# A change to a kernel

A Trainium2 kernel in raw Bass. Each change is traced through the code before it is run; then its result is given, and at the end why.

## The inputs

From the reference program:

~~~python
kernel_name = 'mk_conv_preact_d2_conv_nchw128_r2_3a5c0e'
~~~

The reference program's inputs, by name, type and shape:

~~~text
x: float32 [8, 64, 80, 80]
L0_conv_w_off: float32 [18, 64, 3, 3]
L0_conv_b_off: float32 [18]
L0_conv_w_conv: float32 [64, 64, 3, 3]
L0_conv_b_conv: float32 [64]
L1_conv_gamma: float32 [64]
L1_conv_beta: float32 [64]
L1_conv_w1: float32 [128, 64]
L1_conv_b1: float32 [128]
L1_conv_w2: float32 [64, 128]
L1_conv_b2: float32 [64]
~~~

## The kernel

This version passes the check below. Parts that the changes do not touch are left out, as marked.

~~~python
import itertools
from contextlib import ExitStack
import numpy as np
import concourse.bass as bass
from concourse import mybir
F32 = mybir.dt.float32
BF16 = mybir.dt.bfloat16
F16 = mybir.dt.float16
I32 = mybir.dt.int32
ALU = mybir.AluOpType
ACT = mybir.ActivationFunctionType
AX = mybir.AxisListType
N_IMG, C, H, W = 8, 64, 80, 80
PAIRS = N_IMG // 2
PX = H * W
P = 2 * C
# ... lines 17 to 19 left out
WP = W + 2
HP = H + 2
BAND = 8
BANDS = H // BAND
LAST = PAIRS * BANDS
BPX = BAND * W
TILES = BPX // 128
NT = BANDS * TILES
ROWS = 4
CPX = ROWS * W
# ... lines 30 to 32 left out
IMG_ENTRIES = W + PX
X0 = W + 1
SEG = 16
SPR = W // SEG
SLOTS = P // SEG
NSEG = H * SPR
AHEAD = 64
# ... lines 40 to 42 left out
PIECE = PX // PIECES
PART = 4
LN_SHIFT = 2.0 ** 30
XBUFS = PAIRS
RING = 3
# ... lines 48 to 57 left out
def constants():
# ... lines 59 to 65 left out
    for j in range(4):
        for dy in range(3):
            for part in (0, C):
                sel[part + PART * (3 * j + dy):part + PART * (3 * j + dy) + 3, dy, j] = 1.0
# ... lines 70 to 86 left out
    first = h[:, None] * W + np.arange(SPR) * SEG
    put("place", np.stack([first, 0 * first, first, first % W], 2).reshape(H, -1))
    q = np.arange(PAIRS)
    put("entry", np.stack([q * PX, q, 0 * q, 0 * q]))
# ... lines 91 to 95 left out
class Chain:
    def __init__(self, eng, sem):
        self.eng, self.sem, self.n = eng, sem, 0
    def link(self, ins):
        ins.then_inc(self.sem, 1)
# ... lines 101 to 108 stand in the diff
SPECIAL_STEPS = ((30, 31, 32, 33, 34), (41, 42, 44, 45, 46), (50, 51, 53, 55, 56))
TAIL = 26
FFN_SLOT = {40: 26, 41: 27, 42: 28, 44: 29, 45: 30, 47: 31, 49: 32, 51: 33, 54: 34, 55: 35, 57: 36, 58: 37, 60: 38, 61: 39}
LIST = 2560
# ... lines 113 to 130 stand in the diff
def sums_bands(s):
    return (s - D_LAG,) if D_LAG <= s < D_LAG + LAST else ()
def difference_bands(s):
    i = s + 1 - D_LAG
    if s < LAST - 1:
        return (i,) if i >= 0 else ()
    return tuple(k for k in ((i, i + 1) if s == LAST - 1 else (i + 1,)) if k < LAST)
def ffn_bands(s):
    if s < LAST:
        return sums_bands(s)
    return (FFN_SLOT[s],) if s in FFN_SLOT else ()
def inside_all(i):
    return i if 0 <= i < LAST else None
def program(nc, x_d, x_rows_d, w_off_d, b_off_d, w_conv_d, b_conv_d, gamma_d, beta_d, w1_d, b1_d, w2_d, b2_d, const_d, tables, sums, kmap_d, list_i_d, list_f_d, out_d):
    with ExitStack() as ctx:
        def sb(name, shape, dt=F32):
            return ctx.enter_context(nc.sbuf_tensor(name, shape, dt))
        def sem(name):
            return ctx.enter_context(nc.semaphore(name))
        cst = sb("cst", [P, N_CONST])
        def const(name, rows=P):
            a, b = _COLS[name]
            return cst[0:rows, a:b]
        off_lhs = sb("off_lhs", [P, P])
        selz_h = sb("selz_h", [P, 12], F16)
        b_off_raw = sb("b_off_raw", [P, 2 * TAPS])
        conv_lhs = sb("conv_lhs", [P, 2, TAPS, C], F16)
        conv_scale = sb("conv_scale", [P, 4])
        ident_h = sb("ident_h", [P, P], F16)
# ... lines 160 to 167 left out
        x_all = sb("x_all", [P, X0 + PAIRS * PX + 2 * W])
        xb = [x_all[:, q * PX:(q + 1) * PX + X0 + 2 * W] for q in range(PAIRS)]
# ... lines 170 to 173 left out
        hid = sb("hid", [P, 2, 2, CPX])
        tok = sb("tok", [P, 2, TILES, 2, C])
        zband = sb("zband", [P, 2, BAND, WP], F16)
        zmoved = sb("zmoved", [P, (ZRING * BAND + 2) * W], F16)
        zeros_h = sb("zeros_h", [P, W], F16)
        zero_rows = sb("zero_rows", [W, C])
# ... lines 180 to 182 left out
        wsplit = sb("wsplit", [P, TILES, 2, 2, C], F16)
        wring = sb("wring", [P, 2, RING * BAND + 2, WP], F16)
        xd = sb("xd", [P, 42, 42])
        up = sb("up", [P, BAND, 42])
        hsum = sb("hsum", [P, BAND * (W // 2)])
        s_band = sb("s_band", [P, BPX], BF16)
        q_band = sb("q_band", [P, BPX], BF16)
        raw = xb[PAIRS - 1]
# ... lines 191 to 200 left out
        zfull = raw[:, ZFULL:ZFULL + HP * W // 2].bitcast(F16)
# ... lines 202 to 218 left out
        place = sb("place", [H, SPR, 4], F16)
# ... lines 220 to 246 left out
        hots = [t.bitcast(F16)[:, 0:SPR * NSEG].rearrange("p (s n) -> p s n", n=NSEG)
# ... lines 248 to 257 left out
        e_tail = wring[:].rearrange("p i h w -> p (i h w)").bitcast(F32)[:, 0:2 * BPX].rearrange("p (u n) -> p u n", u=2)
        hid_w = hid[:].rearrange("p k i n -> p (k i n)")
        spread_in, spread_out = hid_w[:, 0:2 * P], hid_w[:, 2 * P:4 * P]
# ... lines 261 to 266 stand in the diff
            return d_band[:, 1] if i < BANDS and i % 2 else g_band[:, :]
        def sums_bank(i):
            return CONV if i < BANDS and i % 2 else TWO
# ... lines 270 to 279 left out
        def y_stored(i):
            sem = (y_tail if in_tail(i) else y_out)[i % 2]
            return sem, sum(in_tail(k) == in_tail(i) for k in range(i % 2, i, 2))
# ... lines 283 to 288 left out
        def band_of(buf, b):
            return buf[:, X0 + b * BPX:X0 + (b + 1) * BPX]
        def chunk_of(buf, b, k):
            return buf[:, X0 + (2 * b + k) * CPX:X0 + (2 * b + k + 1) * CPX]
        ps = ctx.enter_context(nc.psum_tensor("ps", [P, 8, 512], F32))
        flat = ps[:, :, :].rearrange("p b n -> p (b n)")
        TURN, CONV, TWO, FFN, SMALL = 0, 2, 4, 6, 7
        c_in = sem("c_in"); w_off_in = sem("w_off_in"); w_in = sem("w_in")
        setup_dve = sem("setup_dve"); setup_pe = sem("setup_pe"); off_ok = sem("off_ok"); spread_ok = sem("spread_ok"); ws_ok = sem("ws_ok"); shifts_ok = sem("shifts_ok"); ready = sem("ready")
        pool_zero = sem("pool_zero"); table_zero = sem("table_zero")
        x_in = [[sem(f"x_in{j}{k}") for k in range(PIECES)] for j in range(XBUFS)]
        dve = sem("dve"); act_own = sem("act_own")
        grp_in = sem("grp_in"); grp_out = sem("grp_out"); grp_in_a = sem("grp_in_a"); grp_out_a = sem("grp_out_a")
        ln_in = sem("ln_in"); ln_out = sem("ln_out"); ln_in_a = sem("ln_in_a"); ln_out_a = sem("ln_out_a")
        norm_a = sem("norm_a"); norm_b = sem("norm_b"); gain_ok = sem("gain_ok"); gain_ps = sem("gain_ps"); bias_ok = sem("bias_ok")
        g_ok = sem("g_ok")
        z_ps = sem("z_ps"); z_high = sem("z_high"); z_sb = sem("z_sb")
        t_ps = sem("t_ps"); tok_ok = sem("tok_ok")
        tok_out = [sem(f"tok_out{k}") for k in range(2)]
        z_shift = [sem(f"z_shift{k}") for k in range(2)]
        off_ps = sem("off_ps"); pos_ok = sem("pos_ok"); idx_ok = sem("idx_ok")
        gat_in = [sem(f"gat_in{k}") for k in range(2)]
        corners_ok = sem("corners_ok"); high_ok = sem("high_ok"); wtok_ok = sem("wtok_ok")
        w_ps = sem("w_ps"); w_sb = sem("w_sb")
        conv_ps = sem("conv_ps"); x1_ok = sem("x1_ok")
        d_ok = sem("d_ok"); pool_own = sem("pool_own"); xd_ok = sem("xd_ok"); feat_ok = sem("feat_ok"); e_ok = sem("e_ok")
        m_ps = sem("m_ps"); m_sb = sem("m_sb")
        m_out = [sem(f"m_out{k}") for k in range(2)]
        maps_in = sem("maps_in")
        sm_pe = sem("sm_pe"); sm_dve = sem("sm_dve")
        lst_ok = sem("lst_ok"); kmap_ok = sem("kmap_ok"); kmap_out = sem("kmap_out"); counts_in = sem("counts_in")
        r_act = sem("r_act"); r_dve = sem("r_dve"); r_pe = sem("r_pe"); r_own = sem("r_own"); ln_r = sem("ln_r"); cur_ok = sem("cur_ok")
        list_out = sem("list_out"); list_in = sem("list_in"); place_in = sem("place_in")
        r_done = sem("r_done"); y_fix = sem("y_fix"); pair_done = sem("pair_done")
        h_ps = sem("h_ps"); h_sb = sem("h_sb"); f_ps = sem("f_ps")
        y_ok = sem("y_ok")
        y_tail = [sem(f"y_tail{k}") for k in range(2)]
        y_out = [sem(f"y_out{k}") for k in range(2)]
# ... lines 327 to 334 left out
        def _(sp):
            sp.dma_start(cst[:, :], const_d).then_inc(c_in, 16)
            def load_x_piece(q, k):
                sp.dma_start(xb[q][:, X0 + k * PIECE:X0 + (k + 1) * PIECE], x_d[q][:, k * PIECE:(k + 1) * PIECE])\
# ... lines 339 to 351 left out
                    if v is not None:
                        sp.dma_start(vec[half * C:(half + 1) * C, k:k + 1],
                                     v.rearrange("(c a) -> c a", a=1)).then_inc(w_in, 16)
# ... lines 355 to 368 stand in the diff
                for im in range(2):
                    for dy in range(2):
                        first = im * IMG_ENTRIES + W - dy * W + b * BPX
                        sp.dma_start(tables[q][first:first + BPX, dy * C:(dy + 1) * C].rearrange("(t p) c -> p t c", p=P),
                                     tokens_of(i).rearrange("p (t i c) -> p t i c", t=TILES, i=2)[:, :, im, :]).then_inc(tok_out[i % 2], 16)
            def shift_taps(i):
                b, u = i % BANDS, i % 2
                at = 1 + BAND * (b % ZRING)
                if i < WHOLE:
                    sp.wait_ge(z_sb, AHEAD + i + 1)
                    if i >= BANDS:
# ... lines 380 to 386 stand in the diff
                    copies.append((1 + BAND * ZRING, 0, 1))
                if b % ZRING == ZRING - 1:
                    copies.append((0, BAND - 1, 1))
                sp.wait_ge(z_sb, AHEAD + i + 1)
                sp.wait_ge(off_ps, AHEAD + (i if b == 0 else i - 1))
# ... lines 392 to 398 stand in the diff
                    sp.dma_start(zmoved[0:P - 16, (at + BAND) * W:(at + BAND + 1) * W], zeros_h[0:P - 16, :]).then_inc(z_shift[u], 16)
            def store_sums(i):
                q, b = divmod(i, BANDS)
# ... lines 402 to 406 left out
            def store_y(i):
# ... lines 408 to 410 left out
                sp.dma_start(out_d[:, q * PX + b * BPX:q * PX + (b + 1) * BPX], y_of(i)).then_inc(y_stored(i)[0], 16)
            def load_maps(q):
                for u in range(2):
                    sp.wait_ge(m_out[u], AHEAD + 16 * 3 * pair_rows(q, u))
                if q == 2:
                    sp.wait_ge(wtok_ok, AHEAD + LAST)
                if q == 3:
                    sp.wait_ge(off_ps, AHEAD + LAST)
                for kind in range(3):
                    sp.dma_start(all_maps[q][:, kind], sums[kind].rearrange("i (h w) -> h i w", w=W)).then_inc(maps_in, 16)
                sp.dma_start(below[0:H - 1], sums[1][:, W:PX].rearrange("i (h w) -> h i w", w=W)).then_inc(maps_in, 16)
            def store_counts(q):
                sp.wait_ge(kmap_ok, q + 1)
                sp.dma_start(kmap_d[q * PX:(q + 1) * PX].rearrange("(h w) i -> h (w i)", w=W), kmap_px[:].rearrange("p w i -> p (w i)")).then_inc(kmap_out, 16)
            def store_list(q):
                done = SLOTS if q < PAIRS - 1 else 0
                sp.wait_ge(lst_ok, q + 1)
                sp.wait_ge(list_out, 16 * 2 * (q + 1))
                base = sp.value_load(runs[0:1, 1:2], min_val=0, max_val=LIST - NSEG)
                sp.dma_start(list_i_d[0, :, bass.ds(base, NSEG - done)], list_i[q][0:2, done:NSEG]).then_inc(list_out, 16)
                sp.dma_start(list_f_d[0, :, bass.ds(base, NSEG - done)], list_f[q][2:4, done:NSEG]).then_inc(list_out, 16)
            def load_counts(q):
                sp.wait_ge(lst_ok, q + 1)
                sp.wait_ge(kmap_out, 16 * (q + 1))
                for slot in range(SLOTS):
                    at = sp.value_load(lst[0:1, slot:slot + 1], min_val=0, max_val=PAIRS * PX - SEG)
                    sp.dma_start(counts_b[slot * SEG:(slot + 1) * SEG, :], kmap_d[bass.ds(at, SEG), :]).then_inc(counts_in, 16)
            def store_special(q):
# ... lines 439 to 441 left out
                for slot in range(SLOTS):
                    at = sp.value_load(lst[0:1, slot:slot + 1], min_val=0, max_val=PAIRS * PX - SEG)
                    sp.dma_start(out_d[:, bass.ds(at, SEG)], y_sp[:, slot * SEG:(slot + 1) * SEG]).then_inc(y_fix, 16)
            def all_lists():
                sp.wait_ge(wtok_ok, AHEAD + LAST)
                sp.wait_ge(list_out, 16 * 2 * (PAIRS + 1))
                sp.wait_ge(kmap_out, 16 * PAIRS)
                sp.dma_start(lists, list_i_d).then_inc(list_in, 16)
                sp.wait_ge(list_in, 16)
                rounds = sp.value_load(runs[0:1, 0:1], min_val=1, max_val=NSEG // SLOTS * PAIRS)
                with sp.Fori(0, rounds) as i:
                    for slot in range(SLOTS):
                        at = sp.value_load(lists[0:1, 0, bass.ds(i * SLOTS + slot, 1)], min_val=0, max_val=PAIRS * PX - SEG)
                        if slot == 0:
                            sp.wait_ge(r_done, i + (AHEAD + PAIRS - 1))
                            sp.dma_start(place_b[:], list_f_d[:, :, bass.ds(i * SLOTS, SLOTS)].broadcast_to([P, 2, SLOTS]))\
                              .then_inc(place_in, 16)
                        sp.dma_start(counts_b[slot * SEG:(slot + 1) * SEG, :], kmap_d[bass.ds(at, SEG), :]).then_inc(counts_in, 16)
            def map_steps(s):
# ... lines 461 to 467 left out
                if q is not None:
                    if q < PAIRS - 1:
                        load_counts(q)
# ... lines 471 to 477 stand in the diff
                    sp.wait_ge(off_ps, AHEAD + WHOLE)
                    load_x(3)
# ... lines 480 to 497 stand in the diff
                if s > LAST:
                    for i in sums_bands(s - 1):
                        store_sums(i)
                map_steps(s)
                if s > LAST:
# ... lines 503 to 508 left out
        def _(pool):
            for counter in (d_ok, z_ps, t_ps, wtok_ok, z_sb, z_high, tok_ok, w_sb, w_ps, x1_ok, m_ps, m_sb, feat_ok, h_sb, f_ps, y_ok, e_ok,
                            r_done, conv_ps, off_ps, *tok_out, *m_out, *z_shift, *y_out, *y_tail):
                pool.sem_inc(counter, AHEAD)
# ... lines 513 to 520 stand in the diff
            nc.gpsimd.memset(x_all[:, X0 + PAIRS * PX:], 0.0).then_inc(pool_zero, 1)
            for k in range(PIECES):
                pool.dma_start(xb[1][:, X0 + k * PIECE:X0 + (k + 1) * PIECE], x_d[1][:, k * PIECE:(k + 1) * PIECE]).then_inc(x_in[1][k], 16)
            own = Chain(pool, pool_own)
            def downsample(i):
# ... lines 526 to 528 left out
                img = band_of(xb[q], b).rearrange("p (n b) -> p n b", b=2)
                own.link(nc.gpsimd.tensor_tensor(hsum[:, :], img[:, :, 0], img[:, :, 1], ALU.add))
                hs = hsum[:, :].rearrange("p (h a w) -> p h a w", a=2, w=W // 2)
                rows = xd[:, b * (BAND // 2) + 1:(b + 1) * (BAND // 2) + 1, :]
                own.link(nc.gpsimd.tensor_tensor(rows[:, :, 1:41], hs[:, :, 0, :], hs[:, :, 1, :], ALU.add))
                ins = nc.gpsimd.tensor_copy(rows[:, :, 0:42:41], rows[:, :, 1:41:39])
# ... lines 535 to 547 left out
            for n in range(LAST):
                q, b, u = n // BANDS, n % BANDS, n % 2
                if b == 0 and q > 0:
                    pool.wait_ge(table_zero, 16 * 4 * (PAIRS - 1))
# ... lines 552 to 556 left out
                for t in range(TILES):
                    for im in range(2):
                        pool.indirect_dma_start(gat[:, u, t, im, :], None, (tables[q] if q > 0 else x_rows_d)[:, :],
# ... lines 560 to 562 left out
            for s in range(LAST, END_SLOT):
                downsamples(s)
        @block.scalar
        def _(act):
# ... lines 567 to 573 stand in the diff
                nc.scalar.activation(dst, mid, ACT.Exp, scale=-0.5).then_inc(taken, 1)
            def normalised(i):
                q, b = divmod(i, BANDS)
                act.wait_ge(norm_a, q + 1)
                before = i - 1 if i < BANDS else i
                act.wait_ge(z_ps, AHEAD + before)
                if i >= BANDS:
                    act.wait_ge(t_ps, AHEAD + i - BANDS)
                nc.scalar.activation(normal_of(i), band_of(xb[q], b), ACT.Identity,
                                     bias=sa[:, 8:9], scale=sa[:, 7:8]).then_inc(g_ok, 1)
            def tokens(i):
                act.wait_ge(t_ps, AHEAD + i - BANDS + 1)
                act.wait_ge(tok_out[i % 2], AHEAD + 16 * 4 * ((i - BANDS) // 2))
                nc.scalar.activation(tokens_of(i), flat[:, TURN * 512:TURN * 512 + BPX],
                                     ACT.Copy).then_inc(tok_ok, 1)
            def shift_tap(i):
# ... lines 590 to 596 stand in the diff
            def shifts_times_sums(n):
                act.wait_ge(spread_ok, 3)
                act.wait_ge(ws_ok, n // (BANDS // 2) + 1)
                act.wait_ge(corners_ok, n)
                for t in range(TILES):
                    for im in range(2):
                        at = 2 * (n * TILES + t) + im
                        ins = nc.scalar.activation(shifts[:, t, im, :], shift_of[:, im, :], ACT.Identity, scale=wsum[:, at:at + 1])
# ... lines 605 to 613 stand in the diff
                act.wait_ge(corners_ok, n + 1)
                act.wait_ge(w_ps, AHEAD + n)
                nc.scalar.activation(wsplit[:, :, :, 0, :].rearrange("p t i c -> p (t i) c"),
                                     gat[:, u].rearrange("p t i (k c) -> p (t i) k c", k=2)[:, :, 0, 0:C],
                                     ACT.Copy).then_inc(high_ok, 1)
# ... lines 619 to 625 stand in the diff
                image = flat[:, TURN * 512:TURN * 512 + BPX].bitcast(F16).rearrange("p (i h w) -> p i h w", i=2, w=W)
                if n % RING == 0 and b > 0:
                    nc.scalar.activation(wring[:, :, 0, 1:1 + W], wring[:, :, RING * BAND, 1:1 + W], ACT.Copy)
                    nc.scalar.activation(wring[:, :, RING * BAND + 1, 1:1 + W], image[:, :, 0, :], ACT.Copy)
                nc.scalar.activation(wring[:, :, at:at + BAND, 1:1 + W], image, ACT.Copy).then_inc(w_sb, 1)
            def features(i):
                q, b = divmod(i, BANDS)
                u, sv = i % 2, svs[:, q % 2]
                src = band_of(xb[q], b)
# ... lines 635 to 642 left out
            def pixel_sums(i, k):
# ... lines 644 to 646 left out
                nc.scalar.activation(m_band[:, k * CPX:(k + 1) * CPX], ps[0:96, SMALL, 0:CPX], ACT.Copy).then_inc(m_sb, 1)
            def tail_sums(i):
                bank = CONV
                act.wait_ge(m_ps, AHEAD + 2 * i + 2)
                if i == TAIL + 1:
                    for u in range(2):
                        act.wait_ge(tok_out[u], AHEAD + 16 * 4 * ((LAST - BANDS) // 2))
                else:
                    act.wait_ge(m_out[i % 2], AHEAD + 16 * 3 * (i // 2))
                nc.scalar.activation(sums_of(i).rearrange("p (k n) -> p k n", k=2), ps[0:96, bank:bank + 2, 0:CPX], ACT.Copy).then_inc(m_sb, 2)
            def relu(i, k):
# ... lines 658 to 661 left out
                for im in range(2):
                    ins = nc.scalar.activation(hid[:, k, im, :], ps[:, hidden_bank(i, k) + im, 0:CPX], ACT.Relu, bias=b1_gain[:, q % 2, im:im + 1])
                ins.then_inc(h_sb, 1)
            def own_term(i):
# ... lines 666 to 671 left out
                if in_tail(i):
                    act.wait_ge(conv_ps, AHEAD + 2 * LAST)
                nc.scalar.activation(y_of(i), band_of(xb[q], b), ACT.Identity,
                                     bias=sv[:, 24:25], scale=sv[:, 23:24]).then_inc(e_ok, 1)
            def patches(batch, at, scale, bias):
                for slot in range(SLOTS):
                    ins = nc.scalar.activation(patch[:, slot], x_all[:, bass.ds(at[slot] + X0 - W - 1, 3 * W)].rearrange(
                        "p (r w) -> p r w", w=W)[:, :, 0:SEG + 2], ACT.Identity, bias=bias, scale=scale)
                ins.then_inc(r_act, 1)
                for slot in range(SLOTS):
                    nc.scalar.activation(x_sp[:, slot * SEG:(slot + 1) * SEG], x_all[:, bass.ds(at[slot] + X0, SEG)],
# ... lines 683 to 697 left out
            def relu_special(batch):
                act.wait_ge(r_pe, batch * 4 + 3)
                for im in range(2):
                    ins = nc.scalar.activation(hid_sp[:, im, :], ps[:, TURN + im, 0:P], ACT.Relu, bias=b1)
# ... lines 702 to 708 stand in the diff
            def all_special():
                act.wait_ge(list_in, 16)
                act.wait_ge(lst_ok, PAIRS)
                for i in range(LAST - 4, LAST):
# ... lines 713 to 715 left out
                with act.Fori(0, rounds) as i:
                    batch = i + (PAIRS - 1)
                    q = act.value_load(lists[0:1, 1, bass.ds(i * SLOTS, 1)], min_val=0, max_val=PAIRS - 1)
                    at = [act.value_load(lists[0:1, 0, bass.ds(i * SLOTS + slot, 1)], min_val=0, max_val=PAIRS * PX - SEG)
# ... lines 720 to 738 left out
            def special_squares(s):
                q = pair_at(SPECIAL_STEPS, s)
                if q is not None:
                    act.wait_ge(list_out, 16 * 2 * (q + 2))
                    squares(q)
            rsqrt_seed(sa[:, 4:5], sa[:, 5:6], sa[:, 6:7], ln_in_a, ln_out_a, 1)
            for s in range(FIRST_SLOT, LAST):
                n, a, a1 = inside_all(s), table_bands(s), table_bands(s + 1)
                norm, norm_in = pair_at(NORM_STEPS, s), NORM_IN_SLOT.get(s)
# ... lines 748 to 755 left out
                if n is not None:
                    high_part(n)
                for m in sums_bands(s):
# ... lines 759 to 768 stand in the diff
                        shift_tap(i - 1)
                if s == SPREAD_SLOT:
                    spread_scales()
                if s == BANDS - A_LEAD:
                    shift_tap(BANDS - 1)
                for m in sums_bands(s):
                    pixel_sums(m, 1)
                if norm is not None:
# ... lines 777 to 786 stand in the diff
                    exponents(pair_at(SPECIAL_STEPS, s, 1))
                if norm is not None:
                    seed(norm, 1)
                for i in sums_bands(s + 1):
# ... lines 791 to 800 stand in the diff
                    first_patches(pair_at(MAPS_STEPS, s, 5))
            for s in range(LAST, END_SLOT):
                f, norm = ffn_bands(s), pair_at(NORM_STEPS, s)
                if pair_at(SPECIAL_STEPS, s, 3) is not None:
                    relu_special(pair_at(SPECIAL_STEPS, s, 3))
                if s == LAST:
# ... lines 807 to 834 left out
        def _(v):
# ... lines 836 to 843 left out
            def next_stats(q, first, end):
                for n in range(first, end):
                    v.wait_ge(x_in[q][(n * STAT) // PIECE], 16)
                    ins = nc.vector.bn_stats(stats_a[:, n * 6:(n + 1) * 6], xb[q][:, X0 + n * STAT:X0 + (n + 1) * STAT])
# ... lines 848 to 869 left out
            def setup_offsets():
# ... lines 871 to 873 left out
                for im in range(2):
                    a = slice(im * C, (im + 1) * C)
                    for part in range(2):
                        columns = off_lhs[a, part * C:part * C + 12 * PART].rearrange("p (j a b) -> p j a b", j=4, b=PART)
# ... lines 878 to 896 left out
            def late_setup():
# ... lines 898 to 912 left out
                link(nc.vector.tensor_tensor(conv_lhs[:, 1].rearrange("p t c -> p (t c)"), turned,
                                             conv_lhs[:, 0].rearrange("p t c -> p (t c)"), ALU.subtract))
                link(nc.vector.tensor_copy(w1_dup[:, :], ps[:, 3, 0:P]))
# ... lines 916 to 922 stand in the diff
                b = i % BANDS
                t0 = b % (BANDS // 2) * TILES
                v.wait_ge(off_ps, AHEAD + i + 1)
# ... lines 926 to 932 left out
            def indices(q, half):
# ... lines 934 to 945 left out
                for im in range(2):
                    link(nc.vector.tensor_scalar(idx_i[:, t0:t0 + HALF_NT, im], ent[:].rearrange("p (t i) -> p t i", i=2)[:, :, im],
                                                 float(im * IMG_ENTRIES + W), None, ALU.add))
                for dx in range(2):
                    for dy in range(2):
                        ins = nc.vector.tensor_tensor(wgt[:, 2 * t0:2 * (t0 + HALF_NT), 2 * dx + dy], tent[:, dx, :, 0], tent[:, dy, :, 1],
                                                      ALU.mult)
                        if dx + dy < 2:
# ... lines 954 to 986 left out
            def residual(n):
# ... lines 988 to 991 left out
                xs = band_of(xb[q % XBUFS], b).rearrange("p (k n) -> p k n", k=2)
                nc.vector.scalar_tensor_tensor(out=xs, in0=ps[:, CONV:CONV + 2, 0:CPX], scalar=conv_scale[:, 2:3], in1=xs,
                                               op0=ALU.mult, op1=ALU.add).then_inc(x1_ok, 1)
            def measure(n):
                q, b = n // BANDS, n % BANDS
                x = xb[q % XBUFS]
# ... lines 998 to 1031 left out
            def difference(i):
# ... lines 1033 to 1035 left out
                half = b * (BAND // 2)
                for a in range(2):
                    link(nc.vector.scalar_tensor_tensor(
                        out=upr[:, :, a, :], in0=xd[:, half + 1:half + 1 + BAND // 2, :], scalar=3.0,
                        in1=xd[:, half + 2 * a:half + 2 * a + BAND // 2, :], op0=ALU.mult, op1=ALU.add))
# ... lines 1041 to 1046 left out
                nc.vector.scalar_tensor_tensor(out=d, in0=d, scalar=-1.0 / 64,
                                               in1=band_of(xb[q], b), op0=ALU.mult, op1=ALU.add).then_inc(d_ok, 1)
            def output(i, k):
# ... lines 1050 to 1052 left out
                y = y_of(i)[:, k * CPX:(k + 1) * CPX]
                nc.vector.tensor_tensor(y, ps[:, FFN, 0:CPX], y, ALU.add).then_inc(y_ok, 1)
# ... lines 1055 to 1123 left out
            def masks(px, col, link):
                link(nc.vector.tensor_scalar(inside[:, 0], px, float(W), None, ALU.is_ge))
                link(nc.vector.tensor_scalar(inside[:, 1], px, float(PX - W), None, ALU.is_lt))
# ... lines 1127 to 1146 left out
            def products(batch, gain, link):
# ... lines 1148 to 1153 left out
                for n, dx in ((2, 0), (3, SEG + 1)):
                    edge = patch[:, :, :, dx]
# ... lines 1156 to 1182 left out
            def ranks(batch, link):
# ... lines 1184 to 1187 left out
                low = const("lower")
                for im in range(2):
                    link(nc.vector.tensor_tensor(cmp[:, 1, im].rearrange("p a b -> p (a b)"),
                                                 cmp[:, 1, im].rearrange("p a b -> p (a b)"), low, ALU.mult))
# ... lines 1192 to 1273 left out
            for s in range(FIRST_SLOT, LAST):
                n, a, r = inside_all(s), table_bands(s), inside_all(s - 2)
                norm, norm_in = pair_at(NORM_STEPS, s), NORM_IN_SLOT.get(s)
# ... lines 1277 to 1285 stand in the diff
                    link(weighted(n, 0))
                    link(weighted(n, 1))
                if s > 0:
# ... lines 1289 to 1308 left out
                for i in difference_bands(s):
                    both_differences(i)
                if norm is not None:
# ... lines 1312 to 1318 stand in the diff
                if r is not None:
                    measure(r)
                    if r % BANDS == BANDS - 1:
                        norm_begin(r // BANDS)
                if pair_at(SPECIAL_STEPS, s, 1) is not None:
                    ranks(pair_at(SPECIAL_STEPS, s, 1), link)
# ... lines 1325 to 1334 stand in the diff
                if s + 1 in NORM_IN_SLOT:
                    input_norm_begin(NORM_IN_SLOT[s + 1])
            for s in range(LAST, END_SLOT):
                f, norm = ffn_bands(s - 1) if s > LAST else (), pair_at(NORM_STEPS, s)
                if s == LAST:
                    residual(LAST - 2)
                    measure(LAST - 2)
# ... lines 1342 to 1353 left out
                if s == LAST:
                    residual(LAST - 1)
                    measure(LAST - 1)
# ... lines 1357 to 1367 left out
        def _(pe):
# ... lines 1369 to 1400 left out
            def partial_sums(i):
                bank = sums_bank(i)
                pe.wait_ge(g_ok, i + 1)
                take(bank)
                for k in range(2):
                    ins = nc.tensor.matmul(ps[:, bank + k, 0:CPX], off_lhs[:, :], normal_of(i)[:, k * CPX:(k + 1) * CPX],
                                           start=True, stop=True)
                ins.then_inc(z_ps, 1)
                read[bank] = (z_sb, AHEAD + i + 1)
            def tokens(i):
                pe.wait_ge(g_ok, i + 1)
                take(TURN)
                for t in range(TILES):
                    ins = nc.tensor.transpose(ps[:, TURN + t // 4, (t % 4) * P:(t % 4 + 1) * P], normal_of(i)[:, t * P:(t + 1) * P], ident)
                ins.then_inc(t_ps, 1)
                read[TURN] = (tok_ok, AHEAD + i - BANDS + 1)
            def offsets(i):
                b = i % BANDS
                if i == 0:
                    pe.wait_ge(ready, 1)
                for u in range(2):
                    pe.wait_ge(z_shift[u], AHEAD + 16 * shifts_before(i + 1 if b == BANDS - 1 else i + 2, u))
                take(FFN)
                moved, top = (zfull, b * BAND) if i < WHOLE else (zmoved, b % ZRING * BAND)
                for n in range(TILES):
                    for dy in range(3):
                        at = (top + dy) * W + n * P
                        ins = nc.tensor.matmul(ps[:, FFN, 4 * n:4 * n + 4], moved[:, at:at + P], selz_h[:, 4 * dy:4 * dy + 4],
# ... lines 1429 to 1431 left out
            def turn_back(n):
                pe.wait_ge(wtok_ok, AHEAD + n + 1)
                take(TURN)
                for im in range(2):
                    for t in range(TILES):
                        k = im * TILES + t
                        ins = nc.tensor.transpose(flat[:, TURN * 512 + k * C:TURN * 512 + (k + 1) * C].bitcast(F16),
# ... lines 1439 to 1441 left out
            def convolve(n, k):
                b = n % BANDS
                first = 1 + BAND * (n % RING) + k * ROWS
# ... lines 1445 to 1451 left out
                for a in range(2):
                    for t in order:
                        dy, dx = t // 3, t % 3
                        lo = 1 if b == 0 and k == 0 and dy == 0 else 0
                        hi = ROWS - 1 if b == BANDS - 1 and k == 1 and dy == 2 else ROWS
                        for im in range(2):
                            ins = nc.tensor.matmul(ps[im * C:(im + 1) * C, CONV + k, lo * W:hi * W], conv_lhs[:, a, t, :],
                                                   wring[:, im, first - 1 + dy + lo:first - 1 + dy + hi, dx:dx + W],
                                                   start=(a == 0 and t == order[0]), stop=(a == 1 and t == order[-1]))
                ins.then_inc(conv_ps, 1)
            def hidden(i, k):
# ... lines 1463 to 1467 left out
                for im in range(2):
                    a = slice(im * C, (im + 1) * C)
                    ins = nc.tensor.matmul(ps[:, TWO + im, 0:CPX], w1_gain[a, q % 2, :], chunk_of(xb[q], b, k)[a, :], start=True, stop=True)
                ins.then_inc(h_ps, 1)
                read[TWO] = (h_sb, AHEAD + 2 * i + k + 1)
            def second(i, k):
                pe.wait_ge(h_sb, AHEAD + 2 * i + k + 1)
                take(FFN)
                for im in range(2):
                    ins = nc.tensor.matmul(ps[im * C:(im + 1) * C, FFN, 0:CPX], w2_lhs[:, :], hid[:, k, im, :], start=True, stop=True)
                ins.then_inc(f_ps, 1)
                read[FFN] = (y_ok, AHEAD + 2 * i + k + 1)
            def pixel_sums(i, k):
# ... lines 1481 to 1483 left out
                part = slice(k * CPX, (k + 1) * CPX)
                nc.tensor.matmul(ps[0:32, SMALL, 0:CPX], const("blk"), difference_of(i)[:, part], start=True, stop=True)
                for j in range(2):
                    nc.tensor.matmul(ps[32:64, SMALL, 0:CPX], hash_lhs[:, j, :], s_band[:, part], start=(j == 0), stop=(j == 1))
                nc.tensor.matmul(ps[64:96, SMALL, 0:CPX], blk_bf[:, :], q_band[:, part], start=True, stop=True).then_inc(m_ps, 1)
                read[SMALL] = (m_sb, AHEAD + 2 * i + k + 1)
            def tail_sums(i):
# ... lines 1491 to 1494 left out
                for k in range(2):
                    part = slice(k * CPX, (k + 1) * CPX)
                    nc.tensor.matmul(ps[0:32, bank + k, 0:CPX], const("blk"), difference_of(i)[:, part], start=True, stop=True)
                    for j in range(2):
                        nc.tensor.matmul(ps[32:64, bank + k, 0:CPX], hash_lhs[:, j, :], s_in[:, part], start=(j == 0), stop=(j == 1))
                    nc.tensor.matmul(ps[64:96, bank + k, 0:CPX], blk_bf[:, :], q_in[:, part], start=True, stop=True).then_inc(m_ps, 1)
# ... lines 1501 to 1573 left out
            def after_first(s):
# ... lines 1575 to 1577 left out
                if s in NORM_IN_SLOT:
                    q = NORM_IN_SLOT[s]
# ... lines 1580 to 1613 left out
                nc.tensor.matmul(ps[:, SMALL, 0:2 * P], const("one").broadcast_to([P, P]), spread_in, start=True, stop=True).then_inc(spread_ok, 1)
                read[SMALL] = (spread_ok, 3)
            group_mean(sa, grp_in_a, grp_out_a, 1, ln_in_a, 1)
            pe.wait_ge(off_ok, 1)
# ... lines 1618 to 1624 stand in the diff
                    pixel_sums(m, 0)
                if c1 is not None:
                    convolve(c1, 1)
                after_first(s)
# ... lines 1629 to 1640 stand in the diff
                if n is not None:
                    turn_back(n)
                for m in sums_bands(s):
# ... lines 1644 to 1652 stand in the diff
            for s in range(LAST, END_SLOT):
                if s == LAST:
                    convolve(LAST - 2, 1)
                    hidden(TAIL, 0)
                    pixel_sums(TAIL, 0)
                    convolve(LAST - 1, 0)
                    convolve(LAST - 1, 1)
                    read[CONV] = (x1_ok, AHEAD + LAST)
# ... lines 1661 to 1677 left out
def first_rows(x):
    rows = np.zeros((2, IMG_ENTRIES, 2, C), np.float32)
    for im in range(2):
        pixels = x[im].reshape(C, PX).transpose(1, 0)
        rows[im, W:, 0, :] = pixels
        rows[im, :PX, 1, :] = pixels
    return rows.reshape(2 * IMG_ENTRIES, ENTRY)
def kernel(**inputs):
# ... lines 1686 to 1689 left out
    for name in _INS:
        a = np.ascontiguousarray(inputs[name])
        if name == "x":
            a = a.reshape(PAIRS, P, PX)
# ... lines 1694 to 1700 left out
    args.append({q: nc.dram_tensor(f"table{q}", (2 * IMG_ENTRIES, ENTRY), F32).ap() for q in range(1, PAIRS)})
    args.append(nc.dram_tensor("sums", (3, 2, PX), F32).ap())
    args.append(nc.dram_tensor("kmap_d", (PAIRS * PX, 2), F32).ap())
    args.append(nc.dram_tensor("list_i_d", (1, 2, LIST), I32).ap())
    args.append(nc.dram_tensor("list_f_d", (1, 2, LIST), F32).ap())
    out = nc.dram_tensor("y", (P, PAIRS * PX), F32, kind="ExternalOutput").ap()
# ... lines 1707 to 1709 left out
~~~

## The check

Each version is built for the chip and then run in the instruction-level simulator with its race detector on. The run must end, and the outputs must be finite and agree with the reference within bounds. A version can fail by a data race, a semaphore race, a deadlock, NaN or inf, wrong values, a read of memory that it has not written, or a refusal by the build. The simulator fills memory that was never written with NaN and refuses most reads of bytes that still belong to an earlier tile.

## Change 1, to the kernel above

~~~diff
--- before.py
+++ after.py
@@ -101,8 +101,8 @@
         self.n += 1
         self.eng.wait_ge(self.sem, self.n)
 A_LEAD, D_LAG = 12, 14
-NORM_IN_SLOT = {-1: 1, BANDS - 3: 2, 2 * BANDS - 3: 3}
-STATS_SLOT = {-3: (1, 0, 8), -2: (1, 8, 16), 3: (2, 0, 4), 4: (2, 4, 8), 5: (2, 8, 16), 13: (3, 0, 4), 14: (3, 4, 8), 15: (3, 8, 16)}
+NORM_IN_SLOT = {-3: 1, BANDS - 3: 2, 2 * BANDS - 3: 3}
+STATS_SLOT = {-8: (1, 0, 3), -7: (1, 3, 6), -6: (1, 6, 10), -5: (1, 10, 13), -4: (1, 13, 16), 3: (2, 0, 4), 4: (2, 4, 8), 5: (2, 8, 16), 13: (3, 0, 4), 14: (3, 4, 8), 15: (3, 8, 16)}
 FIRST_SLOT, END_SLOT = -14, 63
 NORM_STEPS = ((12, 13), (22, 23), (32, 33), (41, 42))
 MAPS_STEPS = ((24, 25, 26, 27, 28, 29), (34, 35, 36, 37, 38, 39), (44, 45, 46, 47, 48, 49), (55, 57, 58, 60, 61, 62))
@@ -113,18 +113,16 @@
 SHIFTS = [3 + 3 * (b % ZRING == 0 and b > 0) + 3 * (b % ZRING == ZRING - 1) + (b == 0) + (b == BANDS - 1) for b in range(BANDS)]
 WHOLE = 2 * BANDS
 ZFULL = 3000
-SPREAD_SLOT = -4
+SPREAD_SLOT, LATE_SLOT = -4, -2
 def shifts_before(i, u):
     return sum(SHIFTS[k % BANDS] if k >= WHOLE else 3 for k in range(i) if k % 2 == u)
 def table_bands(s):
     i = s + A_LEAD
-    if s < 2:
-        return {0: (10, 11), 1: (12, 13)}.get(s, (i,) if 0 <= i < BANDS else ())
-    return (i,) if i < LAST else ()
+    return (i,) if 0 <= i < LAST else ()
 def offset_bands(s):
     i = s + A_LEAD - 2
-    if s < 3:
-        return {-1: (8, 9), 1: (10,), 2: (11, 12)}.get(s, (i - 1,) if 0 <= i - 1 < 8 else ())
+    if s < 0:
+        return (8, 9) if s == -1 else (i - 1,) if i > 0 else ()
     return (i,) if i < LAST else ()
 def pair_at(steps, s, step=0):
     return next((q for q, slots in enumerate(steps) if slots[step] == s), None)
@@ -261,6 +259,9 @@
         scale_of, shift_of = (spread_out[:, k * P:(k + 1) * P].rearrange("p (i c) -> p i c", i=2) for k in range(2))
         wsum = hid_w[:, 4 * P:4 * P + 2 * NT]
         shifts = e_band[:, 0, :].rearrange("p (t i c) -> p t i c", t=TILES, i=2)
+        z_first = xb[2][:, X0:X0 + BANDS * BAND * WP // 2].bitcast(F16).rearrange("p (b h w) -> p b h w", b=BANDS, w=WP)
+        def zband_of(i):
+            return z_first[:, i] if i < BANDS else zband[:, i % 2]
         def tokens_of(i):
             return tok[:, i % 2].rearrange("p t i c -> p (t i c)")
         def normal_of(i):
@@ -355,14 +356,15 @@
             sp.dma_start(vec[:, 3:4], b1_d.rearrange("(c a) -> c a", a=1)).then_inc(w_in, 16)
             sp.dma_start(w2_raw[:, :], w2_d).then_inc(w_in, 16)
             sp.dma_start(b_off_raw[:, :], b_off_d.rearrange("(a n) -> a n", a=1).broadcast_to([P, 2 * TAPS])).then_inc(w_in, 16)
-            sp.wait_ge(pool_zero, 5)
-            for d in (list_i_d.bitcast(F32), list_f_d):
-                sp.dma_start(d.rearrange("o a (p c) -> (o a p) c", c=C), zero_rows[:, :]).then_inc(list_out, 16)
-            for q in range(1, PAIRS):
-                for im in range(2):
-                    a = im * IMG_ENTRIES
-                    sp.dma_start(tables[q][a:a + W, 0:C], zero_rows[:, :]).then_inc(table_zero, 16)
-                    sp.dma_start(tables[q][a + PX:a + PX + W, C:2 * C], zero_rows[:, :]).then_inc(table_zero, 16)
+            sp.wait_ge(pool_zero, 6)
+            def zero_rows_out():
+                for d in (list_i_d.bitcast(F32), list_f_d):
+                    sp.dma_start(d.rearrange("o a (p c) -> (o a p) c", c=C), zero_rows[:, :]).then_inc(list_out, 16)
+                for q in range(1, PAIRS):
+                    for im in range(2):
+                        a = im * IMG_ENTRIES
+                        sp.dma_start(tables[q][a:a + W, 0:C], zero_rows[:, :]).then_inc(table_zero, 16)
+                        sp.dma_start(tables[q][a + PX:a + PX + W, C:2 * C], zero_rows[:, :]).then_inc(table_zero, 16)
             def store_tokens(i):
                 q, b = divmod(i, BANDS)
                 sp.wait_ge(tok_ok, AHEAD + i - BANDS + 1)
@@ -380,7 +382,7 @@
                         sp.wait_ge(off_ps, AHEAD + BANDS)
                     for dx in range(2 if i < BANDS else 3):
                         sp.dma_start(zfull[dx:P - 16:PART, (1 + b * BAND) * W:(1 + (b + 1) * BAND) * W].rearrange("p (h w) -> p h w", w=W),
-                                     zband[dx:P - 16:PART, u, :, dx:dx + W]).then_inc(z_shift[u], 16)
+                                     zband_of(i)[dx:P - 16:PART, :, dx:dx + W]).then_inc(z_shift[u], 16)
                     return
                 copies = [(at, 0, BAND)]
                 if b % ZRING == 0 and b > 0:
@@ -392,7 +394,7 @@
                 for to, first, rows in copies:
                     for dx in range(3):
                         sp.dma_start(zmoved[dx:P - 16:PART, to * W:(to + rows) * W].rearrange("p (h w) -> p h w", w=W),
-                                     zband[dx:P - 16:PART, u, first:first + rows, dx:dx + W]).then_inc(z_shift[u], 16)
+                                     zband_of(i)[dx:P - 16:PART, first:first + rows, dx:dx + W]).then_inc(z_shift[u], 16)
                 if b == 0:
                     sp.dma_start(zmoved[0:P - 16, 0:W], zeros_h[0:P - 16, :]).then_inc(z_shift[u], 16)
                 if b == BANDS - 1:
@@ -471,7 +473,11 @@
                     store_list(q)
             for s in range(FIRST_SLOT, LAST):
                 a = table_bands(s)
+                if s == BANDS - A_LEAD:
+                    zero_rows_out()
                 if s == 1:
+                    for u in range(2):
+                        sp.wait_ge(z_shift[u], AHEAD + 16 * shifts_before(BANDS, u))
                     load_x(2)
                 if s == BANDS:
                     sp.wait_ge(ready, 3)
@@ -480,18 +486,15 @@
                 map_steps(s)
                 if a and a[0] >= WHOLE and a[0] % BANDS == 1:
                     shift_taps(a[0] - 1)
-                for i in a[0:1]:
+                for i in a:
                     if i >= BANDS:
                         store_tokens(i)
                 for m in sums_bands(s):
                     store_sums(m)
                     store_y(m)
-                for i in a[0:1]:
+                for i in a:
                     if i < WHOLE or i % BANDS > 0:
                         shift_taps(i)
-                for i in a[1:]:
-                    store_tokens(i)
-                    shift_taps(i)
                 if pair_at(SPECIAL_STEPS, s, 4) is not None:
                     store_special(pair_at(SPECIAL_STEPS, s, 4))
             for s in range(LAST, END_SLOT):
@@ -513,8 +516,9 @@
             nc.gpsimd.memset(zero_rows[:, :], 0.0).then_inc(pool_zero, 1)
             nc.gpsimd.memset(zeros_h[:, :], 0.0).then_inc(pool_zero, 1)
             nc.gpsimd.memset(zband[:], 0.0).then_inc(pool_zero, 1)
+            nc.gpsimd.memset(z_first[:, :, :, 0:WP:WP - 1].rearrange("p b h w -> p (b h) w"), 0.0).then_inc(pool_zero, 1)
+            nc.gpsimd.memset(zfull, 0.0).then_inc(pool_zero, 1)
             nc.gpsimd.memset(zmoved[:, :], 0.0).then_inc(pool_zero, 1)
-            nc.gpsimd.memset(zfull, 0.0).then_inc(pool_zero, 1)
             nc.gpsimd.memset(wring[:], 0.0).then_inc(pool_zero, 1)
             nc.gpsimd.memset(patch[:], 0.0).then_inc(pool_zero, 1)
             nc.gpsimd.memset(x_all[:, 0:X0], 0.0).then_inc(pool_zero, 1)
@@ -567,7 +571,7 @@
             own = Chain(act, act_own)
             act.preload_act_table_set("natural_log_exp_and_others")
             act.wait_ge(c_in, 16)
-            act.wait_ge(pool_zero, 3)
+            act.wait_ge(pool_zero, 4)
             def rsqrt_seed(src, mid, dst, given, taken, count):
                 act.wait_ge(given, count)
                 own.link(nc.scalar.activation(mid, src, ACT.Ln))
@@ -590,7 +594,7 @@
                 act.wait_ge(pool_zero, 5)
                 act.wait_ge(z_sb, AHEAD + i + 1)
                 act.dma_start(zfull[2:P - 16:PART, (1 + i * BAND) * W:(1 + (i + 1) * BAND) * W].rearrange("p (h w) -> p h w", w=W),
-                              zband[2:P - 16:PART, i % 2, :, 2:2 + W]).then_inc(z_shift[i % 2], 16)
+                              zband_of(i)[2:P - 16:PART, :, 2:2 + W]).then_inc(z_shift[i % 2], 16)
             def spread_scales():
                 act.wait_ge(spread_ok, 2)
                 nc.scalar.activation(spread_out, ps[:, SMALL, 0:2 * P], ACT.Copy).then_inc(spread_ok, 1)
@@ -605,9 +609,10 @@
                 ins.then_inc(shifts_ok, 1)
             def partial_sums(i):
                 act.wait_ge(z_ps, AHEAD + i + 1)
-                act.wait_ge(z_shift[i % 2], AHEAD + 16 * shifts_before(i, i % 2))
+                if i >= BANDS:
+                    act.wait_ge(z_shift[i % 2], AHEAD + 16 * shifts_before(i, i % 2))
                 act.wait_ge(z_sb, AHEAD + i)
-                nc.scalar.activation(zband[:, i % 2, :, 1:1 + W], ps[:, sums_bank(i):sums_bank(i) + 2, 0:CPX].rearrange("p k (r w) -> p k r w", w=W),
+                nc.scalar.activation(zband_of(i)[:, :, 1:1 + W], ps[:, sums_bank(i):sums_bank(i) + 2, 0:CPX].rearrange("p k (r w) -> p k r w", w=W),
                                      ACT.Copy).then_inc(z_high, 1)
             def high_part(n):
                 u = n % 2
@@ -619,7 +624,7 @@
             def to_ring(n):
                 b, at = n % BANDS, 1 + BAND * (n % RING)
                 if n == 0:
-                    act.wait_ge(pool_zero, 6)
+                    act.wait_ge(pool_zero, 7)
                 act.wait_ge(w_ps, AHEAD + n + 1)
                 act.wait_ge(conv_ps, AHEAD + 2 * (n - 2))
                 act.wait_ge(w_sb, AHEAD + n)
@@ -702,7 +707,7 @@
                 ins.then_inc(r_act, 1)
             def first_patches(q):
                 act.wait_ge(lst_ok, q + 1)
-                act.wait_ge(pool_zero, 9)
+                act.wait_ge(pool_zero, 10)
                 act.wait_ge(r_done, AHEAD + q)
                 at = [act.value_load(lst[0:1, slot:slot + 1], min_val=0, max_val=PAIRS * PX - SEG) for slot in range(SLOTS)]
                 patches(q, at, svr[:, q, 0:1], svr[:, q, 1:2])
@@ -759,10 +764,10 @@
                     relu(m, 1)
                 if pair_at(SPECIAL_STEPS, s, 3) is not None:
                     relu_special(pair_at(SPECIAL_STEPS, s, 3))
-                for i in a1[0:1]:
+                for i in a1:
                     if i < BANDS:
                         normalised(i)
-                for i in a[0:1]:
+                for i in a:
                     if i >= BANDS:
                         tokens(i)
                     elif i > 0:
@@ -777,10 +782,8 @@
                     seed(norm, 0)
                 if norm_in is not None:
                     rsqrt_seed(sa[:, 4:5], sa[:, 5:6], sa[:, 6:7], ln_in_a, ln_out_a, norm_in + 1)
-                for i in a[0:1]:
+                for i in a:
                     partial_sums(i)
-                for i in a[1:]:
-                    normalised(i)
                 if n is not None:
                     to_ring(n)
                 if pair_at(SPECIAL_STEPS, s, 1) is not None:
@@ -791,10 +794,7 @@
                     features(i)
                 for i in ffn_bands(s + 1):
                     own_term(i)
-                for i in a[1:]:
-                    tokens(i)
-                    partial_sums(i)
-                for i in a1[0:1]:
+                for i in a1:
                     if i >= BANDS:
                         normalised(i)
                 if pair_at(MAPS_STEPS, s, 5) is not None:
@@ -916,7 +916,7 @@
                 nc.vector.tensor_copy(w2_lhs[:, :], ps[:, 2, 0:C]).then_inc(ready, 1)
             def low_sums(i):
                 v.wait_ge(z_high, AHEAD + i + 1)
-                low = zband[C:P, i % 2, :, 1:1 + W].rearrange("p (k r) w -> p k r w", k=2)
+                low = zband_of(i)[C:P, :, 1:1 + W].rearrange("p (k r) w -> p k r w", k=2)
                 nc.vector.tensor_tensor(low, ps[C:P, sums_bank(i):sums_bank(i) + 2, 0:CPX].rearrange("p k (r w) -> p k r w", w=W), low,
                                         ALU.subtract).then_inc(z_sb, 1)
             def positions(i):
@@ -1277,9 +1277,9 @@
                 if s <= 0:
                     for i in offset_bands(s - 1):
                         positions(i)
-                        if s < 0 and i % 5 == 4:
+                        if i < BANDS and i % 5 == 4:
                             indices(0, i // 5)
-                if s == 0:
+                if s == LATE_SLOT:
                     late_setup()
                 at_begin(s)
                 if n is not None:
@@ -1312,7 +1312,7 @@
                     norm_scale(norm)
                 if norm_in is not None:
                     input_norm_end(norm_in)
-                for i in a[0:1]:
+                for i in a:
                     low_sums(i)
                 for m in ffn_bands(s):
                     output(m, 1)
@@ -1325,10 +1325,8 @@
                 if norm is not None:
                     norm_gain(norm)
                 at_end(s)
-                for i in a[1:]:
-                    low_sums(i)
                 for i in offset_bands(s - 1):
-                    if i % 5 == 4 and s >= 0:
+                    if i % 5 == 4 and i >= BANDS:
                         indices(i // BANDS, i % BANDS // 5)
                 if s in STATS_SLOT:
                     next_stats(*STATS_SLOT[s])
@@ -1618,7 +1616,7 @@
             for s in range(FIRST_SLOT, LAST):
                 n, c1, c0 = inside_all(s), inside_all(s - 2), inside_all(s - 1)
                 a = table_bands(s)
-                if s == 0:
+                if s == LATE_SLOT:
                     late_setup()
                 for m in sums_bands(s):
                     hidden(m, 0)
@@ -1629,12 +1627,12 @@
                 for m in sums_bands(s):
                     hidden(m, 1)
                     second(m, 0)
-                for i in a[0:1]:
+                for i in a:
                     if i >= BANDS:
                         tokens(i)
                 for m in sums_bands(s):
                     pixel_sums(m, 1)
-                for i in a[0:1]:
+                for i in a:
                     partial_sums(i)
                 if s == SPREAD_SLOT:
                     spread_scales()
@@ -1644,9 +1642,6 @@
                     second(m, 1)
                 if c0 is not None:
                     convolve(c0, 0)
-                for i in a[1:]:
-                    tokens(i)
-                    partial_sums(i)
                 for i in offset_bands(s):
                     offsets(i)
                 at_end(s)
~~~

### Trace

1. The diff in its order.
 - Slot tables: `NORM_IN_SLOT` for pair 1 goes from -1 to -3, and its statistics are spread over slots -8..-4. `LATE_SLOT` is -2. `table_bands` loses its double slots, and `offset_bands` the one at slot 2.
 - New `z_first` in `xb[2]`, and `zband_of(i)` (bands 0..9 in `z_first`, later ones in `zband[:, i % 2]`).
 - SP: `pool_zero` wait 5 -> 6, and zero rows issued at slot -2. `shift_taps` reads `zband_of`, `load_x(2)` gets two `z_shift` waits, and the `a[1:]` loops go.
 - Pool: memset of `z_first` edge columns, with `zfull` before `zmoved`.
 - ACT: `pool_zero` counts +1 (3->4, 6->7, 9->10). `partial_sums` waits on `z_shift` only for `i >= BANDS`.
 - DVE and PE: `low_sums` on `zband_of`, `late_setup` at -2, `a[1:]` blocks removed.

2. Slot tables. `table_bands(s)` gives bands 0..9 at slots -12..-3, 10 at -2, 11 at -1, 12 at 0. `offset_bands(s)` gives 0 at -9, 7 at -2, (8, 9) at -1, 10 at 0. No band is skipped or repeated. Statistics 0..16 of pair 1 are complete after slot -4, and `input_norm_begin` follows `next_stats` in that slot. Does the early norm overwrite `sa[:, 7:9]` while pair 0 still needs it? `normalised(9)` is issued by ACT at slot -4, and ACT's `rsqrt_seed` for pair 1 comes at slot -3. `input_norm_end` consumes that seed, since its result needs the rsqrt. `normalised(10)` waits `norm_a >= 2`. This closes as far as the printed lines go.

3. `pool_zero`. New order: zero_rows 1, zeros_h 2, zband 3, z_first 4, zfull 5, zmoved 6, wring 7, patch 8, x_all head 9, tail 10. ACT at 4 covers its writes to `zband` and `z_first`. `shift_tap` at 5 covers `zfull`, SP at 6 covers `zmoved`, `to_ring` at 7 covers `wring`, and `first_patches` at 10 covers the tail. All counts agree.

4. Shape of `z_first`. `BANDS * BAND * WP // 2` = 10*8*82/2 = 3280 fp32 columns = 6560 fp16 = 10 x 8 x 82. It fits in PX = 6400 columns. The memset slice `0:82:81` hits columns 0 and 81, exactly those that dx = 0 and dx = 2 read outside 1..80. The memset writes SBUF, which Pool may do. ACT writes columns 1..80 on all partitions and DVE rewrites C..P. `zband_of(i)[C:P, :, 1:1 + W]` has three dimensions, as the rearrange needs. Legal, and every byte is written before its read.

5. `load_x(2)` over `z_first` at slot 1. The wait is `z_shift[u] >= AHEAD + 16 * 15`. Bands 10 and 12 also increment `z_shift[0]` before that; can they stand in for band 8? `shift_taps(10)` first waits `off_ps >= AHEAD + 10`. The tenth `off_ps` follows `offsets(9)`, whose own wait is `shifts_before(10, u)` = 15 for each u. So whether this closes depends on what the `offsets` waits themselves prove. With all fifteen DMAs of one parity counted and no sixteenth issued, the value 240 is unambiguous. This closes.

6. Deadlock around slot -1. SP holds `shift_taps(10)` until `off_ps` = AHEAD + 10, which PE makes in slot -1 after `partial_sums(11)`. ACT's `partial_sums(11)` waits `z_shift[1]` at AHEAD + 240 (bands 1, 3, 5, 7, 9), not band 10. ACT issues `shift_tap(9)` in slot -2 before `partial_sums(10)`. `positions(8)` starts DVE slot 0, and DVE slot -1 needs only `partial_sums(11)`. No cycle in the printed lines.

7. The removed wait. Previously ACT ran `act.wait_ge(z_shift[i % 2], AHEAD + 16 * shifts_before(i, i % 2))` before band i for all i. For i = 2 that was `z_shift[0] >= AHEAD + 48`, i.e. band 0's three DMAs done. Buffer reuse no longer needs it for i < 10, as each band has its own slab. Did it order anything else? It also kept band 2's increments from being issued before band 0's were all in.

8. The consumer. PE `offsets(i)` waits `z_shift[u] >= AHEAD + 16 * shifts_before(i + 2, u)`. For `offsets(0)`: u = 0 needs 48 (band 0), u = 1 needs 48 (band 1). Issuers on `z_shift[0]`:
 - band 0: SP dx 0 and dx 1, then ACT dx 2 by `shift_tap(0)` in slot -11;
 - band 2: SP dx 0 and dx 1 in slot -10, then ACT dx 2 in slot -9.
 
 What gates SP's band 2 DMAs? For `i < WHOLE` and `i < BANDS` only `sp.wait_ge(z_sb, AHEAD + i + 1)`, so `z_sb` = AHEAD + 3. That comes from `low_sums(2)` after ACT `partial_sums(2)`, which now waits only `z_ps` AHEAD + 3 and `z_sb` AHEAD + 2. PE's `partial_sums(2)` needs `g_ok` 3 and its bank's `z_sb`. None of these includes completion of a band 0 DMA.

9. Could the issue order save it? Band 0's dx 2 is on the ACT queue, band 2's dx 0 and dx 1 on SP. The Trainium skill's page on DMA says completion is not FIFO even per issuing engine. It also says that two DMAs in flight on one semaphore let a later one's early engine completions fill the count of the earlier. That is this case: up to 96 increments are possible against a wait for 48, with band 0 still partly unlanded.

10. Is PE perhaps always past its wait before band 2 is issued? `offsets(0)` stands in slot -9, after PE's `partial_sums(3)`. Band 3 uses CONV, last used by band 1, so `take` needs `z_sb` of band 1, and nothing there holds SP back. SP's band 2 DMAs belong to slot -10 and depend on nothing from `offsets(0)`. They can be issued before or during PE's wait, normally before it. The same holds for `offsets(1)` with bands 1 and 3 at 48, and for a middle trip: `offsets(4)` waits `z_shift[0]` at AHEAD + 144 (bands 0, 2, 4) while band 6 may be in flight. The last pair-0 trips, 8 and 9, wait for all 15 and are sound.

11. Later bands. For i = 12 ACT still waits `z_shift[0] >= AHEAD + 288` before writing `zband`, so band 12's DMAs follow band 10's completion. The flaw is confined to bands 0..9.

12. Zero rows at slot -2. They write rows `a:a + W` columns 0:C and the last W rows columns C:2C. `store_tokens(10)` starts at row W for dy 0, so the bytes are disjoint. Pool waits for the full `table_zero` total. This closes.

13. Weighing. The removed ACT wait leaves `z_shift[u]` with DMAs of two same-parity bands unordered against PE's intermediate waits in `offsets(0..7)`. Different increments can satisfy them. The direct consequence would be PE reading `zfull` before a tap has landed, but the first thing met is the ambiguous wait itself. The forecast is a semaphore race on `z_shift` in the first slots; numerical values may well come out right under the simulator's timing.

Verdict before the run: it fails with a semaphore race (chance of passing: 17 in 100).

### Result

The version failed with a semaphore race.

~~~text
SemaphoreRace: SP (I-82) increments semaphore 151:z_shift0 from 112 to 128 and is not ordered after PE (I-9565)'s wait for it >= 112, which can be met by SP (I-76) (incremented it to 80), Activation (I-3254) (incremented it to 96), SP (I-77) (incremented it to 112) and also by Activation (I-3254) (incremented it to 96), SP (I-77) (incremented it to 112) and this update: on hardware the wait may pass after either.
~~~

## Trying a fix

Steps 7 to 9 found this fault. I-9565 is the wait of `offsets(0)` for 64 + 48 = 112. I-76, I-3254 and I-77 are band 0's three DMAs, and I-82, raising 112 to 128, is SP's first DMA of band 2. Both issuers, SP and ACT, need band `i - 2` landed before band `i` is issued.

~~~diff
--- before.py
+++ after.py
@@ -381,4 +381,6 @@
                     if i >= BANDS:
                         sp.wait_ge(off_ps, AHEAD + BANDS)
+                    if i >= 2:
+                        sp.wait_ge(z_shift[u], AHEAD + 16 * shifts_before(i, u))
                     for dx in range(2 if i < BANDS else 3):
                         sp.dma_start(zfull[dx:P - 16:PART, (1 + b * BAND) * W:(1 + (b + 1) * BAND) * W].rearrange("p (h w) -> p h w", w=W),
@@ -593,4 +595,6 @@
             def shift_tap(i):
                 act.wait_ge(pool_zero, 5)
+                if i >= 2:
+                    act.wait_ge(z_shift[i % 2], AHEAD + 16 * shifts_before(i, i % 2))
                 act.wait_ge(z_sb, AHEAD + i + 1)
                 act.dma_start(zfull[2:P - 16:PART, (1 + i * BAND) * W:(1 + (i + 1) * BAND) * W].rearrange("p (h w) -> p h w", w=W),
~~~

Every increment of band `i` now follows all counted increments of band `i - 2`, on both queues, so the intermediate waits of `offsets` count one set only. `partial_sums` keeps writing its own slab without that wait. The new waits need only DMAs issued in earlier slots, so no cycle appears. The remaining risk is a second fault hidden behind the first, in the earlier `late_setup`, the earlier norm or left-out users of `xb[2]`. Chance of passing: 79 in 100.

The patched version passed the check.

The run confirms that the semaphore race is gone and that no hidden fault fails the check; the patched version was not run on a chip. The patch cures the fault, at the cost of the overlap between DMAs of same-parity bands. The try says that both issuers need band `i - 2` landed; that is one way to keep the rule, and ordering band `i`'s DMAs after the PE wait concerned would be another. For `i < BANDS`, `partial_sums(i)` has no `z_shift` wait of its own, but from band 3 on it stands behind `shift_tap(i - 1)` on ACT, which now waits for band `i - 3`. In `shift_taps` the new wait adds no order from band 10 on, since ACT already waited.

## Why change 1 failed

A wait for at least a count is sound when every other increment is ordered after the wait, or after the increments that the wait counted. The message applies this rule, and the Trainium skill's DMA page gives the reason for it.

Before the change, ACT's unconditional wait in `partial_sums` kept it: SP and ACT issue a band's DMAs only after `z_sb`, which follows that call. The added `if i >= BANDS:` took this away.

A chip could be harmed too: completion is not FIFO, so PE could read `zfull` before band 0's rows land (not run).

The trace in hindsight. The trace's forecast was right. Steps 7 to 9 decided it: the skipped ACT wait, PE's count for band 0, and band 2's SP DMAs gated only by `z_sb`.

Step 6 is false in "DVE slot -1 needs only `partial_sums(11)`". At s = -1, `offset_bands(s - 1)` is (7,), so `positions(7)` also waits for `off_ps` at AHEAD + 8. `offsets(7)` stands in PE's slot -2, so no cycle follows.

Step 2's norm ordering rested partly on left-out lines, as it said. The patched version keeps the early norm, the `pool_zero` counts, the `z_first` layout and the zero rows at slot -2, which settles those doubts for the check.

To carry over. When a change gives each band its own buffer and so drops a reuse wait, check whether that wait also kept a later band's DMA increments off a semaphore that another engine waits on at an intermediate count. Order each issuer's later DMAs after the counted ones or after the wait itself, or give bands whose DMAs can be in flight together separate semaphores, each waited on at its full count.
